# Five-layer graph attention stack with layer normalisation, two graphs per turn

A Trainium2 kernel in raw Bass, and a series of changes to it. Each change is traced through the code, then its result is given.

The kernel takes two graphs per turn, one per slot, through five attention layers; layer 1 has eight heads and the others one. The sync engine loads `xin` and `adj_sb`, restacks the head operands and stores `result`, while the tensor engine does every projection, score, transpose and weighted sum in four PSUM banks per slot. The scalar engine evacuates PSUM and runs the exponentials; the vector engine makes masks, maxima, remainders and normalisation; GpSimd makes residuals, low parts and the reciprocal standard deviation. Before the loop the weights pass through the four places of `stage` and are split into high and low halves. All order between engines comes from semaphores, most of them one per slot, whose thresholds grow with the turn number `i`.

## The inputs

The reference program's inputs, by name, type and shape:

~~~text
x: float32 [32, 256, 256]
adj: int32 [32, 256, 256]
L0_gnn_Wq: float32 [256, 256]
L0_gnn_Wk: float32 [256, 256]
L0_gnn_Wv: float32 [256, 256]
L0_gnn_Wo: float32 [256, 256]
L0_gnn_bo: float32 [256]
L0_gnn_gamma: float32 [256]
L0_gnn_beta: float32 [256]
L1_gnn_Wq: float32 [256, 256]
L1_gnn_bq: float32 [256]
L1_gnn_Wk: float32 [256, 256]
L1_gnn_bk: float32 [256]
L1_gnn_Wv: float32 [256, 256]
L1_gnn_bv: float32 [256]
L1_gnn_Wo: float32 [256, 256]
L1_gnn_bo: float32 [256]
L1_gnn_gamma: float32 [256]
L1_gnn_beta: float32 [256]
L2_gnn_Wq: float32 [2, 128, 256]
L2_gnn_bq: float32 [2, 128]
L2_gnn_Wk: float32 [2, 128, 256]
L2_gnn_bk: float32 [2, 128]
L2_gnn_Wc: float32 [2, 256, 256]
L2_gnn_ln_g: float32 [2, 256]
L2_gnn_ln_b: float32 [2, 256]
L3_gnn_Wq: float32 [256, 256]
L3_gnn_Wk: float32 [256, 256]
L3_gnn_Wv: float32 [256, 256]
L3_gnn_Wo: float32 [256, 256]
L3_gnn_bo: float32 [256]
L3_gnn_gamma: float32 [256]
L3_gnn_beta: float32 [256]
~~~

## The kernel

This version passes the check below.

~~~python
from contextlib import ExitStack
import concourse.bass as bass
from concourse import mybir
P = 128
N = 256
D = 256
C = N // P
HEADS = 8
HD = D // HEADS
LAYERS = 5
ONE_HEAD = [0, 2, 3, 4]
SLOTS = 2
BIG = 1.0e30
EPS = 1e-5
F32 = mybir.dt.float32
F32R = mybir.dt.float32r
F16 = mybir.dt.float16
BF16 = mybir.dt.bfloat16
I32 = mybir.dt.int32
ALU = mybir.AluOpType
ACT = mybir.ActivationFunctionType
AX = mybir.AxisListType
RAW = ["q0T", "k0T", "v0T", "o0", "q3T", "k3T", "v3T", "o3", "q1", "k1", "v1", "o1", "qk2", "qk3", "c2", "c3"]
USED = ["qk_0", "vo_0", "q1", "k1", "v1", "o1", "qk2", "c2", "qk3", "c3", "qk_4", "vo_4"]
ROWS = ["g0", "g1", "g2", "g3", "g4", "b0", "b1", "b2", "b3", "b4", "bo0", "bo1", "bo4"]
COLS = ["g0", "g1", "g2", "g3", "b0", "b1", "b2", "b3", "bq1", "bk1", "bv1", "bqk2", "bqk3"]
PROJ = {(0, "g"): 1, (0, "v"): 2, (1, "q"): 3, (1, "k"): 4, (1, "v"): 5, (2, "g"): 6, (2, "v"): 7,
        (3, "g"): 8, (3, "v"): 9, (4, "g"): 10, (4, "v"): 11}
PROJS = len(PROJ)
SCORE = {0: 1, 2: 10, 3: 11, 4: 12}
SCORES = 12
STACK_DMAS = 2 * 4 * 4
def graph_stack_kernel(nc, x, adj, weights, rows, cols, out):
    graphs = x.shape[0]
    turns = graphs // SLOTS
    with ExitStack() as ctx:
        def sb(name, shape, dt=F32):
            return ctx.enter_context(nc.sbuf_tensor(name, [P] + shape, dt))
        def sem(name):
            return ctx.enter_context(nc.semaphore(name))
        def sems(name):
            return [sem(f"{name}{s}") for s in range(SLOTS)]
        ident = sb("ident", [P])
        identb = sb("identb", [P], BF16)
        hi_w = {n: sb(f"wh_{n}", [C, D], F32R) for n in USED}
        lo_w = {n: sb(f"wl_{n}", [C, D], F32R) for n in USED}
        row = {n: sb(f"row_{n}", [D]) for n in ROWS}
        col = sb("col", [len(COLS), C])
        unit = sb("unit", [2, C])
        half = sb("half", [C])
        eps = sb("eps", [C])
        wait_cell = [sb(f"wait_cell{s}", [1]) for s in range(SLOTS)]
        stage = sb("stage", [4, C, D])
        spread = sb("spread", [C, P])
        def per_slot(name, shape, dt=F32):
            return [sb(f"{name}{s}", shape, dt) for s in range(SLOTS)]
        xin = per_slot("xin", [C, D])
        adj_sb = per_slot("adj_sb", [C, N], I32)
        mask = per_slot("mask", [C, N], BF16)
        xres = per_slot("xres", [C, D])
        xt = per_slot("xt", [C, N])
        xt_hi = per_slot("xt_hi", [C, N], F32R)
        xt_lo = per_slot("xt_lo", [C, N], F32R)
        g_hi = per_slot("g_hi", [C, N], F32R)
        g_lo = per_slot("g_lo", [C, N], F32R)
        v_hi = per_slot("v_hi", [C, D], F32R)
        v_lo = per_slot("v_lo", [C, D], F32R)
        prob = per_slot("prob", [C, N])
        pt_hi = per_slot("pt_hi", [C, N], F32R)
        pt_lo = per_slot("pt_lo", [C, N], F32R)
        k_hi, k_lo = pt_hi, pt_lo
        q_stack = per_slot("q_stack", [HEADS, N], F32R)
        k_stack = per_slot("k_stack", [HEADS, N], F32R)
        v_rest = prob
        v_parts = per_slot("v_parts", [C, HEADS, 3, HD + 1], BF16)
        shifted = per_slot("shifted", [2, C, N], BF16)
        ht_hi = per_slot("ht_hi", [2, C, N], F16)
        ht_lo = per_slot("ht_lo", [2, C, N], F16)
        ht = per_slot("ht", [2, C, N])
        head_out = per_slot("head_out", [C, HEADS, HD + 1])
        heads_n = per_slot("heads_n", [C, D])
        neg_max = per_slot("neg_max", [SCORES, C])
        alive = per_slot("alive", [C, HEADS])
        alive1 = per_slot("alive1", [C])
        total = per_slot("total", [C])
        scale_row = per_slot("scale_row", [C])
        scale_row2 = per_slot("scale_row2", [C])
        den = per_slot("den", [C, HEADS])
        inv = per_slot("inv", [C, HEADS])
        y = per_slot("y", [C, D])
        stats = per_slot("stats", [C, 6])
        mean_var = per_slot("mean_var", [C, 2])
        var_eps = per_slot("var_eps", [C])
        rstd = per_slot("rstd", [C])
        result = per_slot("result", [C, D])
        bank = [[ctx.enter_context(nc.psum_tensor(f"bank{s}{b}", [P, 512], F32)) for b in range(4)]
                for s in range(SLOTS)]
        def two(b):
            return b[:, :].rearrange("p (c n) -> p c n", c=C)
        cols_in, rows_in, ident_made = sem("cols_in"), sem("rows_in"), sem("ident_made")
        raw_in = [sem(f"raw_in{k}") for k in range(4)]
        raw_split, prep_product, prep_hi = sem("raw_split"), sem("prep_product"), sem("prep_hi")
        prep_chain, weights_ready = sem("prep_chain"), sem("weights_ready")
        const_made, rows_ready, spread_made, bias_product = sem("const_made"), sem("rows_ready"), sem("spread_made"), sem("bias_product")
        x_in, x_used = sems("x_in"), sems("x_used")
        adj_in, mask_made = sems("adj_in"), sems("mask_made")
        x_turned, xt_made, xt_hi_made, xt_lo_made = sems("x_turned"), sems("xt_made"), sems("xt_hi_made"), sems("xt_lo_made")
        projected, proj_hi, proj_lo = sems("projected"), sems("proj_hi"), sems("proj_lo")
        scored, max_found, exp_made = sems("scored"), sems("max_found"), sems("exp_made")
        p_turned, p_hi, p_lo = sems("p_turned"), sems("p_hi"), sems("p_lo")
        attended, summed, stats_made, mean_made = sems("attended"), sems("summed"), sems("stats_made"), sems("mean_made")
        inv_step = sems("inv_step")
        eps_added, rstd_made, normed, scaled_up, res_made = sems("eps_added"), sems("rstd_made"), sems("normed"), sems("scaled_up"), sems("res_made")
        q_stacked, k_stacked, v2_made, v3_made = sems("q_stacked"), sems("k_stacked"), sems("v2_made"), sems("v3_made")
        shift_made, scored_t, head_exp, head_lo = sems("shift_made"), sems("scored_t"), sems("head_exp"), sems("head_lo")
        head_done, head_read, heads_normed = sems("head_done"), sems("head_read"), sems("heads_normed")
        stored, heads_chain = sems("stored"), sems("heads_chain")
        block = ctx.enter_context(nc.Block())
        def cc(name, c):
            i = COLS.index(name)
            return col[:, i, c:c + 1]
        @block.sync
        def _(sp):
            sp.dma_start(col[:, :, :], cols).then_inc(cols_in, 16)
            for n, name in enumerate(RAW):
                if n >= 4:
                    sp.wait_ge(raw_split, n - 3)
                sp.dma_start(stage[:, n % 4], weights[n].rearrange("(c p) n -> p c n", p=P)).then_inc(raw_in[n % 4], 16)
                if n == 0:
                    for m, r in enumerate(ROWS):
                        sp.dma_start(row[r][:, :], rows[:, m, :]).then_inc(rows_in, 16)
            with sp.Fori(0, turns) as i:
                for s in range(SLOTS):
                    sp.wait_ge(x_used[s], i)
                    sp.dma_start(xin[s][:, :, :], x[i * SLOTS + s].rearrange("(c p) d -> p c d", p=P)).then_inc(x_in[s], 16)
                    sp.wait_ge(mask_made[s], i)
                    sp.dma_start(adj_sb[s][:, :, :], adj[i * SLOTS + s].rearrange("(c p) d -> p c d", p=P)).then_inc(adj_in[s], 16)
                for s in range(SLOTS):
                    for which, sources, dest, done, index in (
                            ("q", (g_hi, g_hi, g_lo, g_lo), q_stack, q_stacked, PROJ[1, "q"]),
                            ("k", (k_hi, k_lo, k_hi, k_lo), k_stack, k_stacked, PROJ[1, "k"])):
                        sp.wait_ge(proj_lo[s], i * PROJS + index)
                        for part in range(4):
                            for h in range(4):
                                sp.dma_start(dest[s][32 * part:32 * part + 32, h::4, :].bitcast(F32),
                                             sources[part][s][32 * h:32 * h + 32, :, :].bitcast(F32)).then_inc(done[s], 16)
                for s in range(SLOTS):
                    sp.wait_ge(res_made[s], (i + 1) * (LAYERS + 1))
                    sp.dma_start(out[i * SLOTS + s].rearrange("(c p) d -> p c d", p=P), result[s][:, :, :]).then_inc(stored[s], 16)
            for s in range(SLOTS):
                sp.wait_ge(stored[s], 16 * turns)
        @block.tensor
        def _(pe):
            pe.wait_ge(ident_made, 3)
            for m in range(4):
                a, b = (2 * m) % 4, (2 * m + 1) % 4
                pe.wait_ge(raw_in[a], 16 * (m // 2 + 1))
                pe.wait_ge(raw_in[b], 16 * (m // 2 + 1))
                if m:
                    pe.wait_ge(prep_chain, m)
                for c in range(C):
                    for e in range(C):
                        mm = pe.matmul(two(bank[0][0])[:, c, :], stage[:, a, e, c * P:(c + 1) * P], stage[:, b, e, :],
                                       start=(e == 0), stop=(e == C - 1))
                mm.then_inc(prep_product, 1)
            pe.wait_ge(spread_made, 2)
            pe.wait_ge(raw_in[RAW.index("o1") % 4], 16 * (RAW.index("o1") // 4 + 1))
            for e in range(C):
                mm = pe.matmul(bank[0][1][:, 0:D], spread[:, e, :], stage[:, RAW.index("o1") % 4, e, :],
                               start=(e == 0), stop=(e == C - 1))
            mm.then_inc(bias_product, 1)
            pe.wait_ge(weights_ready, 1)
            pe.wait_ge(rows_ready, 1)
            def three(dst, l_hi, l_lo, r_hi, r_lo, first, last):
                pe.matmul(dst, l_hi, r_hi, start=first, stop=False)
                pe.matmul(dst, l_hi, r_lo, start=False, stop=False)
                return pe.matmul(dst, l_lo, r_hi, start=False, stop=last)
            def turn_x(i, s, l):
                dst = two(bank[s][0])
                if l == 0:
                    pe.wait_ge(x_in[s], (i + 1) * 16)
                    pe.wait_ge(p_lo[s], i * LAYERS)
                else:
                    pe.wait_ge(normed[s], i * LAYERS + l)
                src = xin[s] if l == 0 else y[s]
                for c in range(C):
                    for d in range(C):
                        mm = pe.transpose(dst[:, d, c * P:(c + 1) * P], src[:, c, d * P:(d + 1) * P], ident[:, :])
                mm.then_inc(x_turned[s], 1)
            def project(i, s, l, what, b, weight, columns=D):
                dst = two(bank[s][b])
                h, w = hi_w[weight], lo_w[weight]
                for c in range(C):
                    for d in range(C):
                        k = slice(c * P, (c + 1) * P)
                        mm = three(dst[:, c, :], h[:, d, k], w[:, d, k], xt_hi[s][:, d, :], xt_lo[s][:, d, :],
                                   d == 0, d == C - 1)
                mm.then_inc(projected[s], 1)
            def values(i, s, l, b, weight):
                dst = two(bank[s][b])
                for c in range(C):
                    for d in range(C):
                        k = slice(c * P, (c + 1) * P)
                        mm = three(dst[:, c, :], xt_hi[s][:, d, k], xt_lo[s][:, d, k], hi_w[weight][:, d, :],
                                   lo_w[weight][:, d, :], d == 0, d == C - 1)
                mm.then_inc(projected[s], 1)
            def begin(i, s, l):
                pe.wait_ge(xt_hi_made[s], i * LAYERS + l + 1)
                pe.wait_ge(xt_lo_made[s], i * LAYERS + l + 1)
                if l == 0:
                    pe.wait_ge(summed[s], i * LAYERS)
                    pe.wait_ge(proj_lo[s], i * PROJS)
                    pe.wait_ge(exp_made[s], i * len(ONE_HEAD))
            def g_and_v(i, s, l):
                begin(i, s, l)
                project(i, s, l, "g", 1, {0: "qk_0", 2: "qk2", 3: "qk3", 4: "qk_4"}[l])
                values(i, s, l, 2, {0: "vo_0", 2: "c2", 3: "c3", 4: "vo_4"}[l])
            def scores(i, s, l):
                dst = two(bank[s][3])
                pe.wait_ge(proj_lo[s], i * PROJS + PROJ[l, "g"])
                if l == 0:
                    pe.wait_ge(mask_made[s], i + 1)
                for c in range(C):
                    k = slice(c * P, (c + 1) * P)
                    pe.matmul(dst[:, c, :], identb[:, :], mask[s][:, c, :], start=True, stop=False)
                    if l in (0, 4):
                        for e in range(C):
                            mm = three(dst[:, c, :], g_hi[s][:, e, k], g_lo[s][:, e, k], xt_hi[s][:, e, :],
                                       xt_lo[s][:, e, :], False, e == C - 1)
                    else:
                        mm = three(dst[:, c, :], g_hi[s][:, 0, k], g_lo[s][:, 0, k], g_hi[s][:, 1, :],
                                   g_lo[s][:, 1, :], False, True)
                mm.then_inc(scored[s], 1)
            def turn_p(i, s, l):
                dst = two(bank[s][0])
                if l == 1:
                    pe.wait_ge(heads_normed[s], i + 1)
                    src = heads_n[s]
                else:
                    pe.wait_ge(exp_made[s], i * len(ONE_HEAD) + ONE_HEAD.index(l) + 1)
                    src = prob[s]
                for c in range(C):
                    for k in range(C):
                        mm = pe.transpose(dst[:, k, c * P:(c + 1) * P], src[:, c, k * P:(k + 1) * P], ident[:, :])
                mm.then_inc(p_turned[s], 1)
            def attend(i, s, l):
                dst = two(bank[s][1])
                pe.wait_ge(p_lo[s], i * LAYERS + l + 1)
                if l != 1:
                    pe.wait_ge(proj_lo[s], i * PROJS + PROJ[l, "v"])
                r_hi, r_lo = (hi_w["o1"], lo_w["o1"]) if l == 1 else (v_hi[s], v_lo[s])
                for c in range(C):
                    for k in range(C):
                        q = slice(c * P, (c + 1) * P)
                        mm = three(dst[:, c, :], pt_hi[s][:, k, q], pt_lo[s][:, k, q], r_hi[:, k, :], r_lo[:, k, :],
                                   k == 0, k == C - 1)
                mm.then_inc(attended[s], 1)
            def head_scores(i, s, h):
                dst = two(bank[s][0])
                if h == 0:
                    pe.wait_ge(q_stacked[s], (i + 1) * 16 * STACK_DMAS // 2)
                    pe.wait_ge(k_stacked[s], (i + 1) * 16 * STACK_DMAS // 2)
                else:
                    pe.wait_ge(max_found[s], i * SCORES + 1 + h)
                for c in range(C):
                    pe.matmul(dst[:, c, :], identb[:, :], mask[s][:, c, :], start=True, stop=False)
                    mm = pe.matmul(dst[:, c, :], q_stack[s][:, h, c * P:(c + 1) * P], k_stack[s][:, h, :],
                                   start=False, stop=True)
                mm.then_inc(scored[s], 1)
            def head_scores_t(i, s, h):
                dst = two(bank[s][1])
                pe.wait_ge(shift_made[s], i * HEADS + h + 1)
                if h:
                    pe.wait_ge(head_exp[s], i * HEADS + h)
                for k in range(C):
                    kk = slice(k * P, (k + 1) * P)
                    pe.matmul(dst[:, k, :], k_stack[s][:, h, kk], q_stack[s][:, h, :], start=True, stop=False)
                    for c in range(C):
                        mm = pe.matmul(dst[:, k, c * P:(c + 1) * P], shifted[s][:, h % 2, c, kk], identb[:, :],
                                       start=False, stop=(c == C - 1))
                mm.then_inc(scored_t[s], 1)
            def head_attend(i, s, h):
                dst = bank[s][2 + h % 2][:, 0:C * 3 * (HD + 1)].rearrange("p (c n) -> p c n", c=C)
                pe.wait_ge(head_lo[s], i * HEADS + h + 1)
                if h == 0:
                    pe.wait_ge(v3_made[s], i + 1)
                if h >= 2:
                    pe.wait_ge(head_read[s], i * HEADS + h - 1)
                for c in range(C):
                    for k in range(C):
                        q = slice(c * P, (c + 1) * P)
                        parts = v_parts[s][:, k, h].rearrange("p a d -> p (a d)")
                        pe.matmul(dst[:, c, :], ht_hi[s][:, h % 2, k, q], parts, start=(k == 0), stop=False)
                        mm = pe.matmul(dst[:, c, HD + 1:], ht_lo[s][:, h % 2, k, q], parts[:, HD + 1:],
                                       start=False, stop=(k == C - 1))
                mm.then_inc(head_done[s], 1)
            with pe.Fori(0, turns) as i:
                for l in range(LAYERS):
                    for s in range(SLOTS):
                        turn_x(i, s, l)
                    if l == 1:
                        for s in range(SLOTS):
                            begin(i, s, l)
                            project(i, s, l, "q", 1, "q1")
                            project(i, s, l, "k", 2, "k1")
                            values(i, s, l, 3, "v1")
                        for r in range(HEADS + 2):
                            for s in range(SLOTS):
                                if r < HEADS:
                                    head_scores(i, s, r)
                                if 1 <= r <= HEADS:
                                    head_scores_t(i, s, r - 1)
                                if r >= 2:
                                    head_attend(i, s, r - 2)
                    else:
                        for s in range(SLOTS):
                            g_and_v(i, s, l)
                        for s in range(SLOTS):
                            scores(i, s, l)
                    for s in range(SLOTS):
                        turn_p(i, s, l)
                    for s in range(SLOTS):
                        attend(i, s, l)
        @block.scalar
        def _(act):
            def xt_copy(i, s, l):
                act.wait_ge(x_turned[s], i * LAYERS + l + 1)
                src = two(bank[s][0])
                for c in range(C):
                    g = unit[:, 0, c:c + 1] if l == 0 else cc(f"g{l - 1}", c)
                    b = unit[:, 1, c:c + 1] if l == 0 else cc(f"b{l - 1}", c)
                    a = act.activation(xt[s][:, c, :], src[:, c, :], ACT.Identity, bias=b, scale=g)
                a.then_inc(xt_made[s], 1)
            def hi_copy(i, s, l, what, b, dst, bias=None):
                act.wait_ge(projected[s], i * PROJS + PROJ[l, what])
                src = two(bank[s][b])
                if bias is None:
                    a = act.activation(dst[:, :, :], src, ACT.Copy)
                else:
                    for c in range(C):
                        a = act.activation(dst[:, c, :], src[:, c, :], ACT.Identity, bias=cc(bias, c))
                a.then_inc(proj_hi[s], 1)
            def exps(i, s, l):
                act.wait_ge(max_found[s], i * SCORES + SCORE[l])
                src = two(bank[s][3])
                n = SCORE[l] - 1
                for c in range(C):
                    a = act.activation(prob[s][:, c, :], src[:, c, :], ACT.Exp, bias=neg_max[s][:, n, c:c + 1],
                                       accum_out=total[s][:, c:c + 1])
                a.then_inc(exp_made[s], 1)
            def turned_hi(i, s, l):
                act.wait_ge(p_turned[s], i * LAYERS + l + 1)
                act.activation(pt_hi[s][:, :, :], two(bank[s][0]), ACT.Copy).then_inc(p_hi[s], 1)
            def head_exps(i, s, h):
                act.wait_ge(scored_t[s], i * HEADS + h + 1)
                if h >= 2:
                    act.wait_ge(head_lo[s], i * HEADS + h - 1)
                    act.wait_ge(head_done[s], i * HEADS + h - 1)
                act.activation(ht_hi[s][:, h % 2], two(bank[s][1]), ACT.Exp)
                act.activation(ht[s][:, h % 2], two(bank[s][1]), ACT.Exp).then_inc(head_exp[s], 1)
            act.wait_ge(weights_ready, 1)
            with act.Fori(0, turns) as i:
                for l in range(LAYERS):
                    for s in range(SLOTS):
                        xt_copy(i, s, l)
                    if l == 1:
                        for s in range(SLOTS):
                            hi_copy(i, s, l, "q", 1, g_hi[s], "bq1")
                            hi_copy(i, s, l, "k", 2, k_hi[s], "bk1")
                            act.wait_ge(projected[s], i * PROJS + PROJ[1, "v"])
                            act.activation(v_parts[s][:, :, :, 2, 0:HD],
                                           bank[s][3][:, :].rearrange("p (c h d) -> p c h d", c=C, h=HEADS),
                                           ACT.Copy).then_inc(proj_hi[s], 1)
                        for r in range(1, HEADS + 1):
                            for s in range(SLOTS):
                                head_exps(i, s, r - 1)
                    else:
                        for s in range(SLOTS):
                            hi_copy(i, s, l, "g", 1, g_hi[s], {2: "bqk2", 3: "bqk3"}.get(l))
                            hi_copy(i, s, l, "v", 2, v_hi[s])
                        for s in range(SLOTS):
                            exps(i, s, l)
                    for s in range(SLOTS):
                        turned_hi(i, s, l)
        @block.vector
        def _(dve):
            dve.memset(unit[:, 0, :], 1.0).then_inc(const_made, 1)
            dve.memset(unit[:, 1, :], 0.0).then_inc(const_made, 1)
            dve.memset(half[:, :], -0.5).then_inc(const_made, 1)
            dve.memset(eps[:, :], EPS).then_inc(const_made, 1)
            for s in range(SLOTS):
                dve.memset(v_parts[s][:, :, :, :, HD:HD + 1], 0.0).then_inc(const_made, 1)
            dve.wait_ge(const_made, 4 + SLOTS)
            for s in range(SLOTS):
                dve.memset(v_parts[s][:, :, :, 2, HD:HD + 1], 1.0).then_inc(const_made, 1)
            dve.wait_ge(cols_in, 16)
            dve.tensor_copy(spread[:, 0, :], cc("bv1", 0).to_broadcast([P, P])).then_inc(spread_made, 1)
            dve.tensor_copy(spread[:, 1, :], cc("bv1", 1).to_broadcast([P, P])).then_inc(spread_made, 1)
            n1, n2, n3 = COLS.index("bq1"), COLS.index("bqk2"), COLS.index("bqk3")
            s1, s2 = HD ** -0.5, 128 ** -0.5
            dve.tensor_scalar(col[:, n1, :], col[:, n1, :], s1, None, ALU.mult)
            dve.tensor_scalar(col[:, n2, 0:1], col[:, n2, 0:1], s2, None, ALU.mult)
            dve.tensor_scalar(col[:, n3, 0:1], col[:, n3, 0:1], s2, None, ALU.mult)
            step = [0]
            def link(instruction):
                instruction.then_inc(prep_hi, 1)
                step[0] += 1
                dve.wait_ge(prep_hi, step[0])
            for m, name in enumerate(["qk_0", "vo_0", "qk_4", "vo_4"]):
                dve.wait_ge(prep_product, m + 1)
                a = two(bank[0][0])
                scale = D ** -0.5 if name.startswith("qk") else 1.0
                link(dve.tensor_scalar(hi_w[name][:, :, :], a, scale, None, ALU.mult))
                dve.scalar_tensor_tensor(lo_w[name][:, :, :], a, scale, hi_w[name][:, :, :].bitcast(F32),
                                         ALU.mult, ALU.subtract).then_inc(prep_chain, 1)
                dve.wait_ge(prep_chain, m + 1)
                dve.sem_inc(raw_split, 2)
            for n in range(8, len(RAW)):
                name = RAW[n]
                dve.wait_ge(raw_in[n % 4], 16 * (n // 4 + 1))
                a = stage[:, n % 4]
                parts = {"q1": ((0, D, s1),), "qk2": ((0, P, s2), (P, D, 1.0)), "qk3": ((0, P, s2), (P, D, 1.0))}
                for lo, hi, scale in parts.get(name, ((0, D, 1.0),)):
                    link(dve.tensor_scalar(hi_w[name][:, :, lo:hi], a[:, :, lo:hi], scale, None, ALU.mult))
                    last = dve.scalar_tensor_tensor(lo_w[name][:, :, lo:hi], a[:, :, lo:hi], scale,
                                                    hi_w[name][:, :, lo:hi].bitcast(F32), ALU.mult, ALU.subtract)
                    link(last)
                if name == "o1":
                    dve.wait_ge(bias_product, 1)
                dve.sem_inc(raw_split, 1)
            dve.sem_inc(weights_ready, 1)
            dve.wait_ge(rows_in, 16 * len(ROWS))
            link(dve.tensor_tensor(row["bo1"][:, :], bank[0][1][:, 0:D], row["bo1"][:, :], ALU.add))
            link(dve.tensor_tensor(row["b0"][:, :], row["b0"][:, :], row["bo1"][:, :], ALU.add))
            link(dve.tensor_tensor(row["b3"][:, :], row["b3"][:, :], row["bo4"][:, :], ALU.add))
            dve.sem_inc(rows_ready, 1)
            def xt_hi_part(i, s, l):
                dve.wait_ge(xt_made[s], i * LAYERS + l + 1)
                dve.tensor_copy(xt_hi[s][:, :, :], xt[s][:, :, :]).then_inc(xt_hi_made[s], 1)
            def lo_part(i, s, l, what, b, dst, hi, bias=None):
                dve.wait_ge(proj_hi[s], i * PROJS + PROJ[l, what])
                src = two(bank[s][b])
                if bias is None:
                    v = dve.tensor_tensor(dst[:, :, :], src, hi[:, :, :].bitcast(F32), ALU.subtract)
                else:
                    for c in range(C):
                        v = dve.scalar_tensor_tensor(dst[:, c, :], src[:, c, :], cc(bias, c),
                                                     hi[:, c, :].bitcast(F32), ALU.add, ALU.subtract)
                v.then_inc(proj_lo[s], 1)
            def row_max(i, s, number, b):
                dve.wait_ge(scored[s], i * SCORES + number)
                dve.tensor_reduce(neg_max[s][:, number - 1, :], two(bank[s][b]), axis=AX.X, op=ALU.max,
                                  negate=True).then_inc(max_found[s], 1)
            def turned_lo(i, s, l):
                dve.wait_ge(p_hi[s], i * LAYERS + l + 1)
                dve.tensor_tensor(pt_lo[s][:, :, :], two(bank[s][0]), pt_hi[s][:, :, :].bitcast(F32),
                                  ALU.subtract).then_inc(p_lo[s], 1)
            def norm(i, s, l):
                src = two(bank[s][1])
                if l != 1:
                    a = ONE_HEAD.index(l)
                    dve.wait_ge(exp_made[s], i * len(ONE_HEAD) + a + 1)
                    n = SCORE[l] - 1
                    dve.tensor_scalar(alive1[s][:, :], neg_max[s][:, n, :], 0.5 * BIG, None, ALU.is_lt).then_inc(inv_step[s], 1)
                    dve.reciprocal(scale_row[s][:, :], total[s][:, :]).then_inc(inv_step[s], 1)
                    dve.wait_ge(inv_step[s], i * 3 * len(ONE_HEAD) + 3 * a + 2)
                    factor = alive1[s][:, :] if l in (2, 3) else unit[:, 0, :]
                    dve.tensor_tensor(scale_row2[s][:, :], scale_row[s][:, :], factor, ALU.mult).then_inc(inv_step[s], 1)
                    dve.wait_ge(inv_step[s], i * 3 * len(ONE_HEAD) + 3 * a + 3)
                dve.wait_ge(attended[s], i * LAYERS + l + 1)
                dve.wait_ge(res_made[s], i * (LAYERS + 1) + l + 1)
                if l == 1:
                    v = dve.tensor_tensor(y[s][:, :, :], src, xres[s][:, :, :], ALU.add)
                else:
                    for c in range(C):
                        v = dve.scalar_tensor_tensor(y[s][:, c, :], src[:, c, :], scale_row2[s][:, c:c + 1],
                                                     xres[s][:, c, :], ALU.mult, ALU.add)
                v.then_inc(summed[s], 1)
                dve.wait_ge(summed[s], i * LAYERS + l + 1)
                for c in range(C):
                    v = dve.bn_stats(stats[s][:, c, :], y[s][:, c, :])
                v.then_inc(stats_made[s], 1)
                dve.wait_ge(stats_made[s], i * LAYERS + l + 1)
                dve.memset(wait_cell[s][:, :], 0.0)
                for c in range(C):
                    v = dve.bn_aggr(mean_var[s][:, c, :], stats[s][:, c, :])
                v.then_inc(mean_made[s], 1)
            def center(i, s, l):
                dve.wait_ge(mean_made[s], i * LAYERS + l + 1)
                dve.wait_ge(rstd_made[s], i * LAYERS + l + 1)
                for c in range(C):
                    v = dve.tensor_scalar(y[s][:, c, :], y[s][:, c, :], mean_var[s][:, c, 0:1], rstd[s][:, c:c + 1],
                                          ALU.subtract, ALU.mult)
                v.then_inc(normed[s], 1)
            def shift(i, s, h):
                dve.wait_ge(max_found[s], i * SCORES + 2 + h)
                if h >= 2:
                    dve.wait_ge(scored_t[s], i * HEADS + h - 1)
                for c in range(C):
                    v = dve.tensor_scalar(shifted[s][:, h % 2, c, :], mask[s][:, c, :], neg_max[s][:, 1 + h, c:c + 1],
                                          None, ALU.add)
                v.then_inc(shift_made[s], 1)
            def head_sum(i, s, h):
                dve.wait_ge(head_done[s], i * HEADS + h + 1)
                src = bank[s][2 + h % 2][:, 0:C * 3 * (HD + 1)].rearrange("p (c a d) -> p c d a", c=C, a=3)
                dve.tensor_reduce(head_out[s][:, :, h, :], src, axis=AX.X, op=ALU.add).then_inc(head_read[s], 1)
            dve.wait_ge(const_made, 4 + 2 * SLOTS)
            with dve.Fori(0, turns) as i:
                for s in range(SLOTS):
                    dve.wait_ge(adj_in[s], (i + 1) * 16)
                    dve.wait_ge(scored[s], i * SCORES)
                    dve.tensor_scalar(mask[s][:, :, :], adj_sb[s][:, :, :], 0.0, -BIG, ALU.is_equal,
                                      ALU.mult).then_inc(mask_made[s], 1)
                for l in range(LAYERS):
                    for s in range(SLOTS):
                        xt_hi_part(i, s, l)
                    if l == 1:
                        for s in range(SLOTS):
                            lo_part(i, s, l, "q", 1, g_lo[s], g_hi[s], "bq1")
                            lo_part(i, s, l, "k", 2, k_lo[s], k_hi[s], "bk1")
                            dve.wait_ge(proj_hi[s], i * PROJS + PROJ[1, "v"])
                            dve.tensor_tensor(v_rest[s][:, :, :].rearrange("p c (h d) -> p c h d", h=HEADS),
                                              bank[s][3][:, :].rearrange("p (c h d) -> p c h d", c=C, h=HEADS),
                                              v_parts[s][:, :, :, 2, 0:HD], ALU.subtract).then_inc(proj_lo[s], 1)
                        for r in range(HEADS + 2):
                            for s in range(SLOTS):
                                if r < HEADS:
                                    row_max(i, s, 2 + r, 0)
                                    shift(i, s, r)
                                if r >= 2:
                                    head_sum(i, s, r - 2)
                        for s in range(SLOTS):
                            dve.tensor_scalar(alive[s][:, :, :], neg_max[s][:, 1:1 + HEADS, :].rearrange("p h c -> p c h"),
                                              0.5 * BIG, None, ALU.is_lt).then_inc(heads_chain[s], 1)
                            dve.wait_ge(head_read[s], (i + 1) * HEADS)
                            dve.wait_ge(heads_chain[s], i * 3 + 1)
                            dve.tensor_tensor(den[s][:, :, :], head_out[s][:, :, :, HD], alive[s][:, :, :],
                                              ALU.mult).then_inc(heads_chain[s], 1)
                            dve.wait_ge(heads_chain[s], i * 3 + 2)
                            dve.reciprocal(inv[s][:, :, :], den[s][:, :, :]).then_inc(heads_chain[s], 1)
                            dve.wait_ge(heads_chain[s], i * 3 + 3)
                            for c in range(C):
                                v = dve.tensor_tensor(heads_n[s][:, c, :].rearrange("p (h d) -> p h d", h=HEADS),
                                                      head_out[s][:, c, :, 0:HD],
                                                      inv[s][:, c, :].unsqueeze(2).to_broadcast([P, HEADS, HD]), ALU.mult)
                            v.then_inc(heads_normed[s], 1)
                    else:
                        for s in range(SLOTS):
                            lo_part(i, s, l, "g", 1, g_lo[s], g_hi[s], {2: "bqk2", 3: "bqk3"}.get(l))
                            lo_part(i, s, l, "v", 2, v_lo[s], v_hi[s])
                        for s in range(SLOTS):
                            row_max(i, s, SCORE[l], 3)
                    for s in range(SLOTS):
                        turned_lo(i, s, l)
                    for s in range(SLOTS):
                        norm(i, s, l)
                    for s in range(SLOTS):
                        center(i, s, l)
        @block.gpsimd
        def _(pool):
            pool.memset(ident[:, :], 0.0).then_inc(ident_made, 1)
            pool.wait_ge(ident_made, 1)
            pool.affine_select(out=ident[:, :], in_=ident[:, :], compare_op=ALU.not_equal, fill=1.0, base=0,
                               pattern=[[-1, P]], channel_multiplier=1).then_inc(ident_made, 1)
            pool.wait_ge(ident_made, 2)
            pool.tensor_copy(identb[:, :], ident[:, :]).then_inc(ident_made, 1)
            pool.wait_ge(rows_ready, 1)
            pool.wait_ge(const_made, 4)
            def residual(i, s, l):
                if l == 0:
                    pool.wait_ge(x_in[s], (i + 1) * 16)
                    pool.wait_ge(summed[s], i * LAYERS)
                    pool.tensor_tensor(xres[s][:, :, :], xin[s][:, :, :],
                                       row["bo0"][:, :].unsqueeze(1).to_broadcast([P, C, D]), ALU.add).then_inc(res_made[s], 1)
                    pool.wait_ge(res_made[s], i * (LAYERS + 1) + 1)
                    pool.wait_ge(x_turned[s], i * LAYERS + 1)
                    pool.sem_inc(x_used[s], 1)
                    return
                pool.wait_ge(normed[s], i * LAYERS + l)
                if l == LAYERS:
                    pool.wait_ge(stored[s], i * 16)
                dst = result[s] if l == LAYERS else xres[s]
                pool.tensor_tensor(dst[:, :, :], y[s][:, :, :],
                                   row[f"g{l - 1}"][:, :].unsqueeze(1).to_broadcast([P, C, D]), ALU.mult).then_inc(scaled_up[s], 1)
                pool.wait_ge(scaled_up[s], i * LAYERS + l)
                pool.tensor_tensor(dst[:, :, :], dst[:, :, :],
                                   row[f"b{l - 1}"][:, :].unsqueeze(1).to_broadcast([P, C, D]), ALU.add).then_inc(res_made[s], 1)
            with pool.Fori(0, turns) as i:
                for l in range(LAYERS):
                    for s in range(SLOTS):
                        if l == 0:
                            residual(i, s, 0)
                        pool.wait_ge(xt_hi_made[s], i * LAYERS + l + 1)
                        pool.tensor_tensor(xt_lo[s][:, :, :], xt[s][:, :, :], xt_hi[s][:, :, :].bitcast(F32),
                                           ALU.subtract).then_inc(xt_lo_made[s], 1)
                    if l > 0:
                        for s in range(SLOTS):
                            residual(i, s, l)
                    if l == 1:
                        for s in range(SLOTS):
                            pool.wait_ge(proj_lo[s], i * PROJS + PROJ[1, "v"])
                            rest = v_rest[s][:, :, :].rearrange("p c (h d) -> p c h d", h=HEADS)
                            for c in range(C):
                                v = pool.tensor_tensor(v_parts[s][:, c, :, 1, 0:HD], rest[:, c],
                                                       unit[:, 0, 0:1].unsqueeze(2).to_broadcast([P, HEADS, HD]), ALU.mult)
                            v.then_inc(v2_made[s], 1)
                            pool.wait_ge(v2_made[s], i + 1)
                            for c in range(C):
                                v = pool.tensor_tensor(v_parts[s][:, c, :, 0, 0:HD], rest[:, c], v_parts[s][:, c, :, 1, 0:HD], ALU.subtract)
                            v.then_inc(v3_made[s], 1)
                        for h in range(HEADS):
                            for s in range(SLOTS):
                                pool.wait_ge(head_exp[s], i * HEADS + h + 1)
                                if h >= 2:
                                    pool.wait_ge(head_done[s], i * HEADS + h - 1)
                                pool.tensor_tensor(ht_lo[s][:, h % 2], ht[s][:, h % 2], ht_hi[s][:, h % 2],
                                                   ALU.subtract).then_inc(head_lo[s], 1)
                    for s in range(SLOTS):
                        pool.wait_ge(mean_made[s], i * LAYERS + l + 1)
                        pool.tensor_tensor(var_eps[s][:, :], mean_var[s][:, :, 1], eps[:, :], ALU.add).then_inc(eps_added[s], 1)
                        pool.wait_ge(eps_added[s], i * LAYERS + l + 1)
                        pool.tensor_tensor(rstd[s][:, :], var_eps[s][:, :], half[:, :], ALU.pow).then_inc(rstd_made[s], 1)
                for s in range(SLOTS):
                    residual(i, s, LAYERS)
def kernel(x, adj, L0_gnn_Wq, L0_gnn_Wk, L0_gnn_Wv, L0_gnn_Wo, L0_gnn_bo, L0_gnn_gamma, L0_gnn_beta,
           L1_gnn_Wq, L1_gnn_bq, L1_gnn_Wk, L1_gnn_bk, L1_gnn_Wv, L1_gnn_bv, L1_gnn_Wo, L1_gnn_bo, L1_gnn_gamma,
           L1_gnn_beta, L2_gnn_Wq, L2_gnn_bq, L2_gnn_Wk, L2_gnn_bk, L2_gnn_Wc, L2_gnn_ln_g, L2_gnn_ln_b,
           L3_gnn_Wq, L3_gnn_Wk, L3_gnn_Wv, L3_gnn_Wo, L3_gnn_bo, L3_gnn_gamma, L3_gnn_beta):
    import numpy as np
    import concourse.bacc as bacc
    from concourse import mybir as mb
    from concourse.bass_utils import run_bass_kernel_spmd
    a = np.asarray
    qk2 = [np.concatenate([a(L2_gnn_Wq)[k].T, a(L2_gnn_Wk)[k].T], axis=1) for k in range(2)]
    weights = np.stack([a(L0_gnn_Wq).T, a(L0_gnn_Wk).T, a(L0_gnn_Wv).T, a(L0_gnn_Wo),
                        a(L3_gnn_Wq).T, a(L3_gnn_Wk).T, a(L3_gnn_Wv).T, a(L3_gnn_Wo),
                        a(L1_gnn_Wq), a(L1_gnn_Wk), a(L1_gnn_Wv), a(L1_gnn_Wo), qk2[0], qk2[1],
                        a(L2_gnn_Wc)[0].T, a(L2_gnn_Wc)[1].T])
    g = [a(L0_gnn_gamma), a(L1_gnn_gamma), a(L2_gnn_ln_g)[0], a(L2_gnn_ln_g)[1], a(L3_gnn_gamma)]
    b = [a(L0_gnn_beta), a(L1_gnn_beta), a(L2_gnn_ln_b)[0], a(L2_gnn_ln_b)[1], a(L3_gnn_beta)]
    rows = np.stack(g + b + [a(L0_gnn_bo), a(L1_gnn_bo), a(L3_gnn_bo)])
    rows = np.ascontiguousarray(np.broadcast_to(rows, (128,) + rows.shape))
    bqk2 = [np.concatenate([a(L2_gnn_bq)[k], a(L2_gnn_bk)[k]]) for k in range(2)]
    cols = np.stack(g[:4] + b[:4] + [a(L1_gnn_bq), a(L1_gnn_bk), a(L1_gnn_bv)] + bqk2)
    cols = cols.reshape(len(cols), 2, 128).transpose(2, 0, 1)
    given = {"x": a(x), "adj": a(adj), "weights": weights, "rows": rows, "cols": cols}
    nc = bacc.Bacc("TRN2", target_bir_lowering=False, num_devices=1)
    arrays, args = {}, []
    for name, v in given.items():
        arrays[f"in_{name}"] = v = np.ascontiguousarray(v)
        args.append(nc.dram_tensor(f"in_{name}", v.shape, mb.dt.from_np(v.dtype), kind="ExternalInput").ap())
    args.append(nc.dram_tensor("out_0", given["x"].shape, mb.dt.float32, kind="ExternalOutput").ap())
    graph_stack_kernel(nc, *args)
    return run_bass_kernel_spmd(nc, [arrays], core_ids=[0]).results[0]["out_0"]
~~~

## The check

Each version is built for the chip and then run in the instruction-level simulator with its race detector on. The run must end, and the outputs must be finite and agree with the reference within bounds. A version can fail by a data race (a PSUM bank conflict among them), a semaphore race, a deadlock, NaN or inf, wrong values, a read of memory that it has not written, or a refusal by the build. The simulator fills memory that was never written with NaN and refuses most reads of bytes that still belong to an earlier tile.

## Change 1, to the kernel above

~~~diff
--- before.py
+++ after.py
@@ -599,10 +599,10 @@
                     if l == 1:
                         for s in range(SLOTS):
                             pool.wait_ge(proj_lo[s], i * PROJS + PROJ[1, "v"])
+                            pool.wait_ge(const_made, 3)
                             rest = v_rest[s][:, :, :].rearrange("p c (h d) -> p c h d", h=HEADS)
                             for c in range(C):
-                                v = pool.tensor_tensor(v_parts[s][:, c, :, 1, 0:HD], rest[:, c],
-                                                       unit[:, 0, 0:1].unsqueeze(2).to_broadcast([P, HEADS, HD]), ALU.mult)
+                                v = pool.tensor_copy(v_parts[s][:, c, :, 1, 0:HD], rest[:, c])
                             v.then_inc(v2_made[s], 1)
                             pool.wait_ge(v2_made[s], i + 1)
                             for c in range(C):
@@ -617,7 +617,8 @@
                                                    ALU.subtract).then_inc(head_lo[s], 1)
                     for s in range(SLOTS):
                         pool.wait_ge(mean_made[s], i * LAYERS + l + 1)
-                        pool.tensor_tensor(var_eps[s][:, :], mean_var[s][:, :, 1], eps[:, :], ALU.add).then_inc(eps_added[s], 1)
+                        pool.wait_ge(const_made, 3)
+                        pool.tensor_scalar(var_eps[s][:, :], mean_var[s][:, :, 1], EPS, None, ALU.add).then_inc(eps_added[s], 1)
                         pool.wait_ge(eps_added[s], i * LAYERS + l + 1)
                         pool.tensor_tensor(rstd[s][:, :], var_eps[s][:, :], half[:, :], ALU.pow).then_inc(rstd_made[s], 1)
                 for s in range(SLOTS):
~~~

On GpSimd the change replaces the product with `unit` by a `tensor_copy`, adds `EPS` as an immediate, and inserts two waits for `const_made` at 3. Two things are to be checked: whether `half` is known to be written before the `ALU.pow` reads it, and whether the copy leaves in part 1 of `v_parts` the bf16 rounding that the following subtraction needs.

The first increments of `const_made` come from the vector engine's memsets in this order: `unit[:, 0, :]`, `unit[:, 1, :]`, `half`, `eps`. The engine's queue is strict FIFO, so a count of 3 means that `half` is written. GpSimd also passes `pool.wait_ge(const_made, 4)` before its loop and the count only grows, so both new waits are already met when reached. The `ALU.pow` still waits for `eps_added[s]`, now raised by the `pool.tensor_scalar`, which adds the same constant `EPS` that the memset put in `eps`.

For part 1, `rest` is fp32 and the destination is bf16. Multiplying by 1.0 left each value unchanged, so product and copy both store `rest` rounded once to bf16. `pool.wait_ge(proj_lo[s], i * PROJS + PROJ[1, "v"])` puts the copy behind the write of `v_rest[s]`. The `c` = 1 copy carries the increment of `v2_made[s]`, one per turn against `i + 1`, and each core does its `c` = 0 share first. The subtraction therefore reads finished roundings and leaves the remainder in part 0.

Verdict: it passes the check.

Result: the version passed the check.

## Change 2, to the kernel above

~~~diff
--- before.py
+++ after.py
@@ -102,7 +102,7 @@
         raw_split, prep_product, prep_hi = sem("raw_split"), sem("prep_product"), sem("prep_hi")
         prep_chain, weights_ready = sem("prep_chain"), sem("weights_ready")
         const_made, rows_ready, spread_made, bias_product = sem("const_made"), sem("rows_ready"), sem("spread_made"), sem("bias_product")
-        x_in, x_used = sems("x_in"), sems("x_used")
+        x_in, x_turned_once, x_kept = sems("x_in"), sems("x_turned_once"), sems("x_kept")
         adj_in, mask_made = sems("adj_in"), sems("mask_made")
         x_turned, xt_made, xt_hi_made, xt_lo_made = sems("x_turned"), sems("xt_made"), sems("xt_hi_made"), sems("xt_lo_made")
         projected, proj_hi, proj_lo = sems("projected"), sems("proj_hi"), sems("proj_lo")
@@ -131,7 +131,8 @@
                         sp.dma_start(row[r][:, :], rows[:, m, :]).then_inc(rows_in, 16)
             with sp.Fori(0, turns) as i:
                 for s in range(SLOTS):
-                    sp.wait_ge(x_used[s], i)
+                    sp.wait_ge(x_turned_once[s], i)
+                    sp.wait_ge(x_kept[s], i)
                     sp.dma_start(xin[s][:, :, :], x[i * SLOTS + s].rearrange("(c p) d -> p c d", p=P)).then_inc(x_in[s], 16)
                     sp.wait_ge(mask_made[s], i)
                     sp.dma_start(adj_sb[s][:, :, :], adj[i * SLOTS + s].rearrange("(c p) d -> p c d", p=P)).then_inc(adj_in[s], 16)
@@ -573,8 +574,7 @@
                     pool.tensor_tensor(xres[s][:, :, :], xin[s][:, :, :],
                                        row["bo0"][:, :].unsqueeze(1).to_broadcast([P, C, D]), ALU.add).then_inc(res_made[s], 1)
                     pool.wait_ge(res_made[s], i * (LAYERS + 1) + 1)
-                    pool.wait_ge(x_turned[s], i * LAYERS + 1)
-                    pool.sem_inc(x_used[s], 1)
+                    pool.sem_inc(x_kept[s], 1)
                     return
                 pool.wait_ge(normed[s], i * LAYERS + l)
                 if l == LAYERS:
~~~

The change replaces `x_used` by `x_turned_once` and `x_kept`, has the sync engine wait for both, and has GpSimd increment `x_kept` without waiting for `x_turned`. Two things are to be checked: whether `x_kept[s]` rises only after `residual` has read `xin[s]`, and whether `x_turned_once[s]` reaches `i` exactly when the transposes of the first `i` turns have read `xin[s]`.

In `residual` the instruction that reads `xin[s]` increments `res_made[s]` on completion. `pool.wait_ge(res_made[s], i * (LAYERS + 1) + 1)` stands before `pool.sem_inc(x_kept[s], 1)`. So `x_kept[s]` is `i` + 1 after turn `i`, and only once that read is over.

The transposes in `turn_x` end with `mm.then_inc(x_turned[s], 1)`; that is the semaphore they raise. `x_turned_once` is named in its declaration and in `sp.wait_ge(x_turned_once[s], i)`, so its value stays 0. In turn 0 the threshold is 0, both slots load, and the turn runs through to its stores.

In turn 1 SP needs `x_turned_once[0]` at 1 and stops ahead of the load of `xin[0]`. `x_in[0]` and `adj_in[0]` stay at 16. The tensor engine waits in `turn_x` for 32 on `x_in[0]`, and GpSimd waits for the same 32. The vector engine waits for 32 on `adj_in[0]`, and the scalar engine for `x_turned[0]` at 6, where five layers left 5. Every engine waits behind SP, and SP waits for a count that stays at 0.

Verdict: it deadlocks.

Result: the version deadlocked.

~~~text
DeadlockException: Deadlock detected!
simulate(): machine quiescent with 9 timeline(s) still parked — deadlock:
  The program has branches, so an instruction said to be still to come may never run.
  Core 0: SP is stuck at I-100 (EventSemaphore, just before kernel.py:136): x_turned_once0 (Sem118) is 0 and must be >= 1. Nothing found on this core adds to it.
  Core 0: DVE is stuck at I-1717 (RegisterAlu, just before kernel.py:513): adj_in0 (Sem122) is 16 and must be >= 32. SP I-109 (DMACopy, kernel.py:138) adds 16 on each pass of its loop, and SP is stuck in that loop at I-100.
  Core 0: PL is stuck at I-2321 (RegisterAlu, just before kernel.py:574): x_in0 (Sem116) is 16 and must be >= 32. SP I-107 (DMACopy, kernel.py:136) adds 16 on each pass of its loop, and SP is stuck in that loop at I-100.
[cut]
~~~

## Change 3, on top of change 1

~~~diff
--- before.py
+++ after.py
@@ -586,6 +586,12 @@
                 pool.tensor_tensor(dst[:, :, :], dst[:, :, :],
                                    row[f"b{l - 1}"][:, :].unsqueeze(1).to_broadcast([P, C, D]), ALU.add).then_inc(res_made[s], 1)
             with pool.Fori(0, turns) as i:
+                for s in range(SLOTS):
+                    pool.wait_ge(adj_in[s], (i + 1) * 16)
+                    pool.wait_ge(scored[s], i * SCORES)
+                    pool.wait_ge(const_made, 3)
+                    pool.tensor_scalar(mask[s][:, :, :], adj_sb[s][:, :, :], 0.0, -BIG, ALU.is_equal,
+                                       ALU.mult).then_inc(mask_made[s], 1)
                 for l in range(LAYERS):
                     for s in range(SLOTS):
                         if l == 0:
~~~

The change makes GpSimd compute `mask[s]` from `adj_sb[s]` at the start of each turn and increment `mask_made[s]`. Two things are to be checked: whether every write of `mask[s]` is ordered against all other accesses to it, and whether `mask_made[s]` reaching `i + 1` means that `mask[s]` of turn `i` is complete and `adj_sb[s]` is no longer being read.

In the version it starts from, the vector engine opens each turn with a `dve.tensor_scalar` that writes `mask[s]` and raises `mask_made[s]`; that loop stays. In turn 0 it waits for `adj_in[0]` at 16 and `scored[0]` at 0. GpSimd's new write of `mask[0]` waits for the same two counts and for `const_made` at 3. Its earlier waits on the vector engine, `rows_ready` and `const_made`, cover preparation only, which ends before the vector engine's mask write. Two engines thus write `mask[0]` with nothing between them: a data race at the start of turn 0.

`mask_made[s]` now rises by 2 per turn, so `i + 1` no longer means that both writes are complete. This is a second fault, but its first use, in `scores`, comes after the projections and so after the two writes. There the tensor engine has also waited for `proj_lo[s]` and `xt_lo_made[s]`, which each engine raises behind its own mask write. SP reloads `adj_sb[s]` after `res_made[s]`, also behind both. Both engines write equal values, so either order leaves the same bytes; the race detector still refuses the unordered pair.

Verdict: it fails with a data race.

Result: the version failed with a data race.

~~~text
RaceCondition: Single-core race (core 0)
WRITE(mask0) without proper synchronization with prior op WRITE(mask0) which is DVE instruction #45, but this WRITE is only synchronized with DVE instructions through #44.
Prior Instruction I-1717 : DVE TensorScalarPtr wait:S[scored0]>=R[DVE_tmp_1714] out=[dt.bfloat16@mask0_set:[[512, 128], [1, 512]]] in=[dt.int32@adj_sb0_set:[[512, 128], [1, 512]], 0, -1000000000000000000000000000000] op0=AluOpType.is_equal reverse0=False op1=AluOpType.mult reverse1=False apply_transpose=False is_tensor_scalar_addr=False is_scalar_tensor_tensor=False is_tensor_tensor_scan=False negate_second_output=False  update:S[mask_made0]++1
[cut]
~~~
